# A change to a kernel

A Trainium2 kernel in raw Bass. Each change is traced through the code before it is run; then its result is given, and at the end why.

## The inputs

The reference program's inputs, by name, type and shape:

~~~text
x: float32 [16, 128, 512]
ctx_2048: float32 [16, 128, 512]
L0_attn_Wq: float32 [512, 512]
L0_attn_Wk: float32 [512, 128]
L0_attn_Wv: float32 [512, 128]
L0_attn_Wo: float32 [512, 512]
L0_attn_b_out: float32 [512]
L0_xattn_Wq: float32 [128, 128]
L0_xattn_bq: float32 [128]
L0_xattn_Wk: float32 [128, 128]
L0_xattn_bk: float32 [128]
L0_xattn_Wv: float32 [128, 128]
L0_xattn_bv: float32 [128]
L0_xattn_Wo: float32 [128, 128]
L0_xattn_bo: float32 [128]
L0_ffn_ln1_w: float32 [512]
L0_ffn_ln2_w: float32 [512]
L0_ffn_Wq: float32 [512, 512]
L0_ffn_Wk: float32 [512, 512]
L0_ffn_Wv: float32 [512, 512]
L0_ffn_Wo: float32 [512, 512]
L0_ffn_A: float32 [512, 16]
L0_ffn_B: float32 [16, 2048]
L0_ffn_W_in_base: float32 [2048, 512]
L0_ffn_W_up_base: float32 [2048, 512]
L0_ffn_W_down: float32 [512, 2048]
L1_attn_Wq: float32 [512, 512]
L1_attn_Wk: float32 [512, 512]
L1_attn_Wv: float32 [512, 512]
L1_attn_Wo: float32 [512, 512]
L1_attn_gamma: float32 [32]
L1_attn_beta: float32 [32]
L1_ffn_router_w: float32 [64, 512]
L1_ffn_router_bias: float32 [64]
L1_ffn_gate_w: float32 [64, 128, 512]
L1_ffn_up_w: float32 [64, 128, 512]
L1_ffn_down_w: float32 [64, 512, 128]
L1_ffn_sh_gate_w: float32 [2, 512, 512]
L1_ffn_sh_up_w: float32 [2, 512, 512]
L1_ffn_sh_down_w: float32 [2, 512, 512]
~~~

## The kernel

This version passes the check below. Parts that the changes do not touch are left out, as marked.

~~~python
import concourse.bass as bass
from concourse import mybir
from contextlib import ExitStack
F32 = mybir.dt.float32
BF16 = mybir.dt.bfloat16
F32R = mybir.dt.float32r
U32 = mybir.dt.uint32
ACT = mybir.ActivationFunctionType
ALU = mybir.AluOpType
AX = mybir.AxisListType
P = 128
# ... lines 12 to 18 stand in the diff
    def __enter__(self):
        self.ctx.__enter__()
        return self
# ... lines 22 to 26 left out
    def sb(self, name, shape, dt=F32):
        return self.ctx.enter_context(self.nc.sbuf_tensor(name, shape, dt))
    def ps(self, name, shape, dt=F32):
        return self.ctx.enter_context(self.nc.psum_tensor(name, shape, dt))
    def sem(self, name):
        s = self.nc.alloc_semaphore(name)
        self.sems.append(s)
        return s
def begun(count):
    return not (isinstance(count, int) and count <= 0)
Q_SIX, K_SIX = (0, 1, 2, 0, 1, 0), (0, 0, 0, 1, 1, 2)
def stack_block(stack, b, j, c):
    return stack[bass.ds(b, 1), :, j * c:(j + 1) * c, :].rearrange("o h c t -> (o h) c t")
def cross_attention(nc, tag, H, x_in, q_stack, k_stack, v_rows, x_out, half_d, dt, wo_d=None, bo_d=None):
    C = P // H
    L = 512
    G = 4
    NG = H // G
# ... lines 45 to 68 stand in the diff
        sem, sb = ph.sem, ph.sb
        q_st = sb(f"{tag}_q_st", [P, RING, 2, L], dt)
        k_st = sb(f"{tag}_k_st", [P, RING, 2, L], dt)
        v_raw = sb(f"{tag}_v_raw", [P, 2, KT, P])
        v_aug = sb(f"{tag}_v_aug", [P, NBS, KT, H, 32])
        probs = sb(f"{tag}_probs", [P, 8, L])
        o_raw = sb(f"{tag}_o_raw", [P, 4, L])
        o_all = sb(f"{tag}_o_all", [P, L])
        sums = sb(f"{tag}_sums", [P, QW])
# ... lines 78 to 84 stand in the diff
        x_res = sb(f"{tag}_x_res", [P, 2, L])
        y = sb(f"{tag}_y", [P, L])
        stats = sb(f"{tag}_stats", [P, 6])
# ... lines 88 to 92 left out
        if PROJ:
            wo = sb(f"{tag}_wo", [P, P])
            bo = sb(f"{tag}_bo", [P, 1])
        s1_ps = ph.ps(f"{tag}_s1", [P, 2, 2, L])
        st_ps = ph.ps(f"{tag}_st", [P, BANKS, L])
# ... lines 98 to 111 stand in the diff
            if UNITS // RING > 2:
                with eng.Fori(1, UNITS // RING - 1) as it:
                    body(it, False, False)
            body(UNITS // RING - 1, False, True)
        def unit_exists(u_off, last):
            return not (last and u_off >= RING)
        def rnd_of(it, jb):
            return it * (NBS // 2) + jb // 2
        def batch_back(it, jb, n):
            return (it, jb - n) if jb >= n else (it - 1, NBS + jb - n)
        def st_bank(j, e):
            return (j * EXPS + e) % BANKS
        def to_load(first, jb, n):
            return not (first and jb < n)
        block = nc.Block()
        with block:
            @block.sync
            def _(sp):
                def load_rows(dst, src, it, j, runs):
                    b, g, s = it * NBS + j // NG, j % NG, j % RING
                    for half in range(2):
                        h = g * G + half * 2
                        for row, block, n in runs:
                            r = 64 * half + row
                            sp.dma_start(dst[r:r + n, s, :, :].bitcast(plain),
                                         src[bass.ds(b, 1), h:h + 2, block:block + n, :].rearrange("o i r t -> (o r) i t")
                                         ).then_inc(stack_ld[s], 16)
                def load_q(it, j):
                    load_rows(q_st, q_stack, it, j, Q_RUNS)
                def load_k(it, j):
                    load_rows(k_st, k_stack, it, j, K_RUNS)
                def load_v(b, i):
                    sp.dma_start(v_raw[:, i % 2, :, :],
                                 v_rows[bass.ds(b, 1), :, :].rearrange("o (k p) c -> p (o k) c", p=P)
                                 ).then_inc(v_ld[i % 2], 16)
# ... lines 147 to 166 stand in the diff
                    sp.wait_ge(o_copied, u + 1)
                    sp.sem_inc(passed_sp, 1)
                    sp.dma_start(o_dram[bass.ds(b, 1), g, :, :].rearrange("o p t -> (o p) t"), o_raw[:, j % 4, :]
                                 ).then_inc(o_stored[j % 4], 16)
                load_q(0, 0)
                sp.wait_ge(ones_low, 1)
                sp.wait_ge(ones_high, 1)
# ... lines 174 to 177 left out
                for dst, src in [(minus_half, half_d)] + ([(wo, wo_d), (bo, bo_d)] if PROJ else []):
                    sp.dma_start(dst[:, :], src).then_inc(const_ld, 16)
                sp.wait_ge(ones_low, 2)
                sp.wait_ge(ones_high, 2)
# ... lines 182 to 188 stand in the diff
                        if unit_exists(j + RING - 1, last):
                            if begun((it * RING + j) * KT):
                                sp.wait_ge(av_done, (it * RING + j) * KT)
                                sp.sem_inc(passed_sp, 1)
# ... lines 193 to 196 left out
                        elif not first:
                            store_o(it - 1, RING - 1)
                        if g == 0 and unit_exists(j + NG, last):
                            if begun(b):
# ... lines 201 to 213 stand in the diff
            def _(pe):
                if PROJ:
                    pe.wait_ge(const_ld, 16 * NCONST)
                def scores(it, j, tt, i):
                    s = j % RING
                    u = (it + j // RING) * RING + j % RING
                    if tt == 0 and i == 0:
                        pe.wait_ge(stack_ld[s], STACK_LOADS * (it + j // RING + 1))
                    n = u * (2 * KT) + tt * 2 + i
                    if begun(n - 1):
                        pe.wait_ge(max_done, n - 1)
                    for half in range(2):
                        r = 64 * half
                        mm = nc.tensor.matmul(s1_ps[:, i, half, :], q_st[r:r + ROWS, s, i, tt * P:(tt + 1) * P],
                                              k_st[r:r + ROWS, s, i, :], start=True, stop=True)
                    mm.then_inc(s1_full, 1)
# ... lines 230 to 236 stand in the diff
                            used = next(n for n in range(1, BANKS + 1) if st_bank(RING - 1, EXPS - n) == st_bank(0, e))
                            if begun(u):
                                pe.wait_ge(exp_done, u * EXPS - used + 1)
                        else:
                            pe.wait_ge(exp_done, u * EXPS + e - BANKS + 1)
                        if e == 1 and begun(y_wait):
                            pe.wait_ge(y_done, y_wait)
                        nc.tensor.matmul(st_ps[:, st_bank(j, e), :],
                                         k_st[r:r + ROWS + MP, s, i, st * P:(st + 1) * P],
                                         q_st[r:r + ROWS + MP, s, i, :], start=True, stop=True).then_inc(st_full, 1)
                def values(it, j, st, part):
                    u = it * RING + j
                    queries = slice(part * L // 2, (part + 1) * L // 2)
                    if part == 0:
# ... lines 251 to 254 left out
                        pe.wait_ge(exp_done, u * EXPS + st * 4 + 4)
                    for i in range(2):
                        for half in range(2):
                            h = half * 2 + i
                            mm = nc.tensor.matmul(o_ps[32 * h:32 * h + 32, queries],
                                                  v_aug[:, (j // NG) % NBS, st, (j % NG) * G + h, :],
                                                  probs[:, (st * 4 + i * 2 + half) % 8, queries],
                                                  start=(st == 0 and part == 0), stop=(st == KT - 1),
# ... lines 263 to 293 left out
                for part in range(2):
                    values(UNITS // RING - 1, RING - 1, KT - 1, part)
                if PROJ:
                    project(B - 2, 0, UNITS * EXPS)
                    project(B - 1, 1, UNITS * EXPS)
            @block.scalar
            def _(act):
                def exps(it, j, e):
                    u = it * RING + j
                    step = u * KT + e // 4
                    act.wait_ge(st_full, u * EXPS + e + 1)
                    if e % 4 == 0 and begun(step - 1):
                        act.wait_ge(av_done, step - 1)
                    nc.scalar.activation(probs[:, e % 8, :], st_ps[:, st_bank(j, e), :], ACT.Exp).then_inc(exp_done, 1)
                def copy_o(it, j):
                    u = it * RING + j
                    act.wait_ge(av_done, (u + 1) * KT)
# ... lines 311 to 313 left out
                def body(it, first, last):
                    for j in range(RING):
                        for e in range(EXPS):
                            exps(it, j, e)
                            if e == 3:
                                if j > 0:
                                    copy_o(it, j - 1)
                                elif not first:
                                    copy_o(it - 1, RING - 1)
                rounds(act, body)
                copy_o(UNITS // RING - 1, RING - 1)
# ... lines 325 to 371 stand in the diff
                        dve.wait_ge(recip_stored, 16 * b)
                    nc.vector.reciprocal(recip_small[:, :], sums[:, :]).then_inc(recip_done, 1)
                def add_residual(b, i, rnd, bank):
                    dve.wait_ge(proj_full, b + 1)
                    dve.wait_ge(x_ld[i % 2], 16 * (rnd + 1))
                    if begun(b):
                        dve.wait_ge(x_done, b)
                    nc.vector.scalar_tensor_tensor(out=y[:, :], in0=st_ps[:, bank, :], scalar=bo[:, 0:1],
                                                   in1=x_res[:, i % 2, :], op0=ALU.add, op1=ALU.add
                                                   ).then_inc(y_done, 1)
                def layer_norm(b, step):
                    if step == 0:
                        dve.wait_ge(y_done, b + 1)
                        nc.vector.bn_stats(stats[:, :], y[:, :]).then_inc(ln_step, 1)
                    if step == 1:
                        dve.wait_ge(ln_step, b * 3 + 1)
                        dve.sem_inc(passed_dve, 1)
                        nc.vector.bn_aggr(mv[:, :], stats[:, :]).then_inc(ln_step, 1)
                    if step == 2:
                        dve.wait_ge(ln_step, b * 3 + 2)
                        nc.vector.tensor_scalar(var_eps[:, :], mv[:, 1:2], LN_EPS, None, ALU.add).then_inc(ln_step, 1)
                def finish_norm(b, i):
                    dve.wait_ge(rstd_done, b + 1)
                    if begun(16 * b):
                        dve.wait_ge(x_stored, 16 * b)
                    nc.vector.tensor_scalar(x_new[:, i % 2, :], y[:, :], mv[:, 0:1], rstd[:, 0:1],
                                            ALU.subtract, ALU.mult).then_inc(x_done, 1)
                dve.wait_ge(const_ld, 16 * NCONST)
                for j in range(AHEAD):
# ... lines 401 to 443 stand in the diff
                op.then_inc(v_ones, 1)
                pool.wait_ge(v_ones, 1)
                pool.wait_ge(const_ld, 16 * NCONST)
                def place_v(it, jb):
                    b = it * NBS + jb
                    pool.wait_ge(v_ld[jb % 2], 16 * (it * (NBS // 2) + jb // 2 + 1))
                    if begun((b - NBS + 1) * NG * KT):
                        pool.wait_ge(av_done, (b - NBS + 1) * NG * KT)
                    pool.sem_inc(passed_pool, 1)
                    for kt in range(KT):
                        op = nc.gpsimd.tensor_copy(v_aug[:, jb % NBS, kt, :, 0:C],
                                                   v_raw[:, jb % 2, kt, :].rearrange("p (h c) -> p h c", c=C))
                    op.then_inc(v_placed, 1)
                def gather_o(it, jb):
# ... lines 458 to 463 left out
                    pool.sem_inc(passed_pool, 1)
                    pool.dma_start(sums[:, :], o_dram[bass.ds(b, 1), :, :, :].rearrange(
                        "o g (h r) (k w) -> (o g h) r k w", r=32, w=QW)[:, C, :, :]).then_inc(sums_moved, 16)
                    if begun(b):
                        pool.wait_ge(o_normed, b)
# ... lines 469 to 475 stand in the diff
                                   ).then_inc(recip_stored, 16)
                    pool.wait_ge(recip_stored, 16 * (b + 1))
                    src = recip_dram[bass.ds(b, 1), :, :].rearrange("o (h k) w -> (o h) (k w)", h=H)
# ... lines 479 to 484 stand in the diff
                        if begun(b):
                            pool.wait_ge(proj_full, b)
                    elif begun(b):
                        pool.wait_ge(y_done, b)
                    nc.gpsimd.tensor_tensor(o_norm[:, :], o_all[:, :], recip[:, :], ALU.mult).then_inc(o_normed, 1)
                    if not PROJ:
                        pool.wait_ge(o_normed, b + 1)
                        pool.wait_ge(x_ld[i % 2], 16 * (rnd + 1))
# ... lines 493 to 498 stand in the diff
                                            ).then_inc(rstd_done, 1)
                def store_x(b, i):
                    pool.wait_ge(x_done, b + 1)
# ... lines 502 to 532 stand in the diff
                pool.wait_ge(x_stored, 16 * B)
def prepare(nc, tag, kind, H, q_parts, k_parts, x_in, ctx_in=None, v_out=None, w=None, perm_d=None,
            cos_d=None, sin_d=None, bias_d=None, v_bias_d=None):
    L = 512
    C = P // H
    KC = P if kind == "gqa" else L
    W = L + KC
    DK = D // P
    STORED = 48 if kind == "gqa" else 32
    with Phase(nc) as ph:
        sem, sb = ph.sem, ph.sb
# ... lines 544 to 567 left out
        whole = sb(f"{tag}_whole", [P, 2, W])
        if kind == "gqa":
            rest = sb(f"{tag}_rest", [P, 2, W])
# ... lines 571 to 598 left out
        with nc.Block() as block:
            @block.sync
            def _(sp):
                for dst, src in consts:
                    if len(dst.shape) == 3:
                        sp.dma_start(dst[:, :, :], src).then_inc(const_ld, 16)
                    else:
                        sp.dma_start(dst[:, :], src).then_inc(const_ld, 16)
                def store(b, i):
# ... lines 608 to 616 left out
                    if kind == "gqa":
                        for out, c0, n in ((q_parts, 0, L), (k_parts, L, KC)):
                            for p in range(3):
                                dst = out[bass.ds(b, 1), p * C:(p + 1) * C, :].rearrange("o c (h t) -> (o h) c t", t=n)
                                sp.dma_start(dst, part[:, i, p, c0:c0 + n]).then_inc(stored[i], 16)
# ... lines 622 to 634 left out
            def _(pe):
                pe.wait_ge(const_ld, 16 * len(consts))
                def project(b, i):
# ... lines 638 to 640 left out
                    if kind == "gqa":
                        for f in range(5):
                            for dk in range(DK):
                                lhs = wq[:, dk, f * P:(f + 1) * P] if f < 4 else wk[:, dk, :]
                                dst = qk_ps[:, 0, f * P:(f + 1) * P] if f < 4 else qk_ps[:, 1, 0:P]
# ... lines 646 to 683 left out
            def _(act):
# ... lines 685 to 696 left out
                def first(b, i):
# ... lines 698 to 713 left out
                def second(b, i):
# ... lines 715 to 717 left out
                    nc.scalar.activation(part[:, i, 0, :], whole[:, i, :], ACT.Copy).then_inc(part1, 1)
                    if kind == "gqa":
                        act.wait_ge(rest_done, b + 1)
                        nc.scalar.activation(part[:, i, 1, :], rest[:, i, :], ACT.Copy).then_inc(part2, 1)
# ... lines 722 to 737 left out
            def _(dve):
# ... lines 739 to 744 left out
                def rope(b, i):
                    dve.wait_ge(swapped, b + 1)
                    nc.vector.tensor_tensor(times_sin[:, i, :], sw_ps[:, i, :, :].rearrange("p a t -> p (a t)")[:, 0:W],
                                            sin[:, :], ALU.mult).then_inc(sin_done, 1)
# ... lines 749 to 754 left out
                def subtract(b, i):
# ... lines 756 to 774 left out
            def _(pool):
                pool.wait_ge(const_ld, 16 * len(consts))
                def cosines(b, i):
# ... lines 778 to 780 left out
                    nc.gpsimd.tensor_tensor(times_cos[:, i, :], raw[:, i, :], cos[:, :], ALU.mult).then_inc(cos_done, 1)
# ... lines 782 to 803 left out
def causal_gqa(nc, tag, H, x_in, q_parts, k_parts, v_rows, x_out, ident_d, sel_o_d, sel_s_d,
               half_d, ident_bf_d, mask_d, mask_t_d, wo_d, bo_d):
    C = P // H
    I = 4
    L = I * P
    G = 4
    NG = H // G
    UNITS = B * NG
    RING = 8
    NBS = RING // NG
    AHEAD = NG + 1
    MROW, MPARTS = 96, 3
    NCONST = 9
    with Phase(nc) as ph:
        sem, sb = ph.sem, ph.sb
        q_st = sb(f"{tag}_q_st", [P, RING, G, L], BF16)
# ... lines 820 to 824 left out
        maxes = sb(f"{tag}_maxes", [P, 2, H * I])
        m_neg = sb(f"{tag}_m_neg", [H * I, P])
        m_rest = sb(f"{tag}_m_rest", [H * I, P])
        m_parts = sb(f"{tag}_m_parts", [H * I, 2, MPARTS, P], BF16)
# ... lines 829 to 847 left out
        s1_ps = ph.ps(f"{tag}_s1", [P, 2, L])
# ... lines 849 to 853 left out
        passed_pool = sem(f"{tag}_passed_pool")
# ... lines 855 to 862 left out
        max_done = sem(f"{tag}_max_done")
        st_full = sem(f"{tag}_st_full")
# ... lines 865 to 873 left out
        m_step = sem(f"{tag}_m_step")
        m_ld = sem(f"{tag}_m_ld")
        y_done = sem(f"{tag}_y_done")
        ln_step = sem(f"{tag}_ln_step")
        rstd_done = sem(f"{tag}_rstd_done")
        x_done = sem(f"{tag}_x_done")
        x_stored = [sem(f"{tag}_x_stored{i}") for i in range(2)]
# ... lines 881 to 885 left out
        def unit_exists(u_off, last):
            return not (last and u_off >= RING)
        with nc.Block() as block:
            @block.sync
            def _(sp):
                for dst, src in ((ident, ident_d), (sel_o, sel_o_d), (sel_s, sel_s_d), (minus_half, half_d),
                                 (ident_bf, ident_bf_d), (mask, mask_d), (mask_t, mask_t_d), (bo, bo_d)):
                    sp.dma_start(dst[:, :], src).then_inc(const_ld, 16)
                sp.dma_start(wo[:, :, :], wo_d).then_inc(const_ld, 16)
                def load_stack(it, j):
# ... lines 896 to 899 left out
                    row = 0
# ... lines 901 to 914 left out
                def send_max(b, j0):
                    sp.wait_ge(m_step, (b + 1) * 5)
                    s0 = j0 % RING
                    for p in range(MPARTS):
                        dst = q_st[MROW + p:MROW + p + 1, s0:s0 + NG, :, :].rearrange("p u h t -> p (u h t)")
                        sp.dma_start(dst, m_parts[:, (j0 // NG) % 2, p, :]).then_inc(m_ld, 16)
# ... lines 921 to 945 left out
            def _(pe):
                pe.wait_ge(const_ld, 16 * NCONST)
                def scores(it, j, h):
# ... lines 949 to 952 left out
                    if begun(n - 1):
                        pe.wait_ge(max_done, n - 1)
# ... lines 955 to 963 left out
                def scores_t(it, j, pair):
                    s, u = j % RING, it * RING + j
                    if pair == 0:
                        pe.wait_ge(m_ld, 16 * MPARTS * (it * NBS + j // NG + 1))
# ... lines 968 to 978 left out
                    mm.then_inc(st_full, 1)
# ... lines 980 to 1026 left out
                def body(it, first, last):
                    for j in range(RING):
                        b, jb, g = it * NBS + j // NG, j // NG, j % NG
                        finish = not (first and jb == 0)
                        more = unit_exists(j - g + NG, last)
# ... lines 1032 to 1094 left out
            def _(dve):
# ... lines 1096 to 1109 left out
                def split_max(b, i, steps):
# ... lines 1111 to 1146 left out
                def layer_norm(b, steps):
# ... lines 1148 to 1163 left out
                def finish_norm(b, i, rnd):
                    dve.wait_ge(rstd_done, b + 1)
                    if begun(16 * rnd):
                        dve.wait_ge(x_stored[i % 2], 16 * rnd)
                    nc.vector.tensor_scalar(x_new[:, i % 2, :], y[:, :], mv[:, 0:1], rstd[:, 0:1],
                                            ALU.subtract, ALU.mult).then_inc(x_done, 1)
# ... lines 1170 to 1174 left out
                def rnd_of(it, jb):
                    return it * (NBS // 2) + jb // 2
                def body(it, first, last):
                    for j in range(RING):
                        b, jb, g = it * NBS + j // NG, j // NG, j % NG
                        finish = not (first and jb == 0)
                        more = unit_exists(j - g + NG, last)
# ... lines 1182 to 1213 left out
            def _(pool):
# ... lines 1215 to 1217 left out
                def place_v(it, jb):
                    b = it * NBS + jb
                    pool.wait_ge(v_ld[jb % 2], 16 * (it * (NBS // 2) + jb // 2 + 1))
                    if begun((b - NBS + 1) * NG):
                        pool.wait_ge(av_done, (b - NBS + 1) * NG)
                    pool.sem_inc(passed_pool, 1)
                    nc.gpsimd.tensor_copy(v_aug[:, jb % NBS, :, 0:C],
                                          v_raw[:, jb % 2, :].rearrange("p (h c) -> p h c", c=C)
                                          ).then_inc(v_placed, 1)
# ... lines 1227 to 1232 left out
                def power(b, i):
                    pool.wait_ge(ln_step, (b + 1) * 3)
                    nc.gpsimd.tensor_tensor(rstd[:, :], var_eps[:, :], minus_half[:, :], ALU.pow
                                            ).then_inc(rstd_done, 1)
                    pool.wait_ge(x_done, b + 1)
                    pool.dma_start(x_out[bass.ds(b, 1), :, :].rearrange("o p t -> p (o t)"),
                                   x_new[:, i % 2, :]).then_inc(x_stored[i % 2], 16)
                place_v(0, 0)
                def rnd_of(it, jb):
                    return it * (NBS // 2) + jb // 2
                def body(it, first, last):
                    for jb in range(NBS):
# ... lines 1245 to 1249 left out
                        if not (first and jb == 0):
                            pit, pj = (it, jb - 1) if jb else (it - 1, NBS - 1)
# ... lines 1252 to 1261 left out
HEADS, HD = 16, 32
# ... lines 1263 to 1274 left out
def gate_attention(nc, tag, x_in, h_t_out, mod_out, wq_d, wk_d, wv_d, wo_d, a_d, ln_d, ident_d, half_d,
# ... lines 1276 to 1279 left out
    AHEAD = 5
    BLOCKS = 2 * DK
    with Phase(nc) as ph:
        sem, sb = ph.sem, ph.sb
# ... lines 1284 to 1309 left out
        maxes = sb(f"{tag}_maxes", [P, 2, HEADS])
        m_neg = sb(f"{tag}_m_neg", [HEADS, P])
        m_rest = sb(f"{tag}_m_rest", [HEADS, P])
        m_parts = sb(f"{tag}_m_parts", [HEADS, 3, P], BF16)
# ... lines 1314 to 1343 left out
        with nc.Block() as block:
            @block.sync
            def _(sp):
# ... lines 1347 to 1353 left out
                def send_max(b):
                    sp.wait_ge(m_step, 5 * (b + 1))
                    for p in range(3):
                        sp.dma_start(m_row[p:P:HD, b % 2, :], m_parts[:, p, :]).then_inc(m_ld, 16)
# ... lines 1358 to 1633 left out
            def _(dve):
# ... lines 1635 to 1647 left out
                def take_x(n):
                    dve.wait_ge(tr_full, n + 1)
                    src = proj_ps[:, 1, :].rearrange("p (f t) -> p f t", f=DK)
# ... lines 1651 to 1673 left out
                def split_max(b):
# ... lines 1675 to 1687 left out
                def normalize(b):
                    dve.wait_ge(sums_full, b + 1)
                    if b > 0:
                        dve.wait_ge(o_normed, b)
                    nc.vector.reciprocal(recip[:, :], misc_ps[:, :]).then_inc(recip_done, 1)
                    dve.wait_ge(recip_done, b + 1)
                    if b > 0:
                        dve.wait_ge(mod_full, b)
                    nc.vector.tensor_tensor(o_norm[:, :], o_ps[:, :], recip[:, :], ALU.mult).then_inc(o_normed, 1)
# ... lines 1697 to 1738 left out
def squared_attention(nc, tag, x_in, x_out, wq_d, wk_d, wv_d, wo_d, gamma_d, beta_d, beta_col_d, ident_d, keep_t_d,
                      eps_sum_d, head_of_d, half_d, q_parts, q_scale, q_heads):
    N = 4 * P
    AHEAD = 5
    BLOCKS = 2 * DK
    NG = DK * HEADS
    with Phase(nc) as ph:
        sem, sb = ph.sem, ph.sb
# ... lines 1747 to 1784 left out
        rest = sb(f"{tag}_rest", [P, D])
# ... lines 1786 to 1794 left out
        x_stored = [sem(f"{tag}_x_stored{i}") for i in range(2)]
# ... lines 1796 to 1816 left out
        with nc.Block() as block:
# ... lines 1818 to 2100 left out
            def _(dve):
# ... lines 2102 to 2156 left out
                def normalize(b):
# ... lines 2158 to 2170 left out
                def layer_norm(b):
                    dve.wait_ge(proj_full, b + 1)
                    dve.wait_ge(res_ld[b % 2], b // 2 * 16 + 16)
                    if b > 0:
                        dve.wait_ge(x_done, b)
                    nc.vector.tensor_tensor(y[:, :], out_bank(b), x_res[:, b % 2, :], ALU.add).then_inc(y_done, 1)
                    dve.wait_ge(y_done, b + 1)
                    nc.vector.bn_stats(stats[:, :], y[:, :]).then_inc(ln_step, 1)
                    dve.wait_ge(ln_step, b * 3 + 1)
                    nc.vector.bn_aggr(mv[:, :], stats[:, :]).then_inc(ln_step, 1)
                    dve.wait_ge(ln_step, b * 3 + 2)
                    nc.vector.tensor_scalar(var_eps[:, :], mv[:, 1:2], LN_EPS, None, ALU.add).then_inc(ln_step, 1)
                def finish_norm(b):
                    dve.wait_ge(rstd_done, b + 1)
                    if b >= 2:
                        dve.wait_ge(x_stored[b % 2], b // 2 * 16)
                        dve.wait_ge(scaled_done, b - 1)
                        dve.wait_ge(high_done, b - 1)
                    nc.vector.tensor_scalar(x_new[:, b % 2, :], y[:, :], mv[:, 0:1], rstd[:, 0:1],
                                            ALU.subtract, ALU.mult).then_inc(x_done, 1)
# ... lines 2191 to 2224 left out
            def _(pool):
# ... lines 2226 to 2234 left out
                def power(b):
                    pool.wait_ge(ln_step, b * 3 + 3)
                    nc.gpsimd.tensor_tensor(rstd[:, :], var_eps[:, :], minus_half[:, :], ALU.pow).then_inc(rstd_done, 1)
                def split(b):
# ... lines 2239 to 2267 left out
GROUPS = B // TOK
TOPK = 4
RING = 4
def feed_forward(nc, tag, NF, h_t_in, x_in, x_out, w_in_d, w_up_d, w_down_d, half_d, mod_in=None, a_d=None,
# ... lines 2272 to 2277 left out
    with Phase(nc) as ph:
        sem, sb = ph.sem, ph.sb
# ... lines 2280 to 2305 left out
        if SPLIT:
            ctx = sb(f"{tag}_ctx", [P, D])
            rest = sb(f"{tag}_rest", [P, D])
# ... lines 2309 to 2317 left out
        passed_pool = sem(f"{tag}_passed_pool")
# ... lines 2319 to 2329 left out
        STEPS = GROUPS * NF
# ... lines 2331 to 2345 left out
        with nc.Block() as block:
# ... lines 2347 to 2383 left out
            def _(pe):
# ... lines 2385 to 2393 left out
                def project(bank, which, n, i, more):
                    last = (w_hi, h_lo)
# ... lines 2396 to 2595 left out
                def power(n):
                    pool.wait_ge(ln_step, n * 3 + 3)
                    nc.gpsimd.tensor_tensor(rstd[:, :], var_eps[:, :], minus_half[:, :], ALU.pow
                                            ).then_inc(rstd_done, 1)
# ... lines 2600 to 2629 left out
def mixture(nc, tag, x_in, out, y_mid, table, y_rows, rw_d, rbias_d, ident_d, before_d, ones_d, iota_d, trash_d,
            token_d, zero_d, w_gate_d, w_up_d, w_down_d, e_gate_d, e_up_d, e_down_d, half_d):
    NF = 8
    STEPS = GROUPS * NF
# ... lines 2634 to 2641 left out
        sem, sb = ph.sem, ph.sb
# ... lines 2643 to 2738 left out
        rows_done, ln_step, rstd_done, x_done = [sem(f"{tag}_{n}") for n in (
            "rows_done ln_step rstd_done x_done").split()]
# ... lines 2741 to 2825 left out
                def transpose(b):
                    pe.wait_ge(x0_ld[b % TOK], ring(b, TOK))
                    if b >= 2:
                        pe.wait_ge(h_hi_done, b - 1)
                    for dk in range(DK):
                        mm = nc.tensor.transpose(gate_ps[:, b % 2, dk * P:(dk + 1) * P],
                                                 x[:, b % TOK, dk * P:(dk + 1) * P], ident[:, :])
                    mm.then_inc(t_full, 1)
# ... lines 2834 to 3172 left out
                def normalize(n, a):
                    nc.vector.bn_stats(stats[:, :], a).then_inc(ln_step, 1)
                    dve.wait_ge(ln_step, n * 3 + 1)
                    nc.vector.bn_aggr(mv[:, :], stats[:, :]).then_inc(ln_step, 1)
                    dve.wait_ge(ln_step, n * 3 + 2)
                    nc.vector.tensor_scalar(var_eps[:, :], mv[:, 1:2], LN_EPS, None, ALU.add).then_inc(ln_step, 1)
                    dve.wait_ge(rstd_done, n + 1)
                    if n >= 2:
                        dve.wait_ge(stored[n % 2], 16 * (n // 2))
                    else:
                        dve.wait_ge(zero_stored, 16)
                    nc.vector.tensor_scalar(x_new[:, n % 2, :], a, mv[:, 0:1], rstd[:, 0:1],
                                            ALU.subtract, ALU.mult).then_inc(x_done, 1)
# ... lines 3186 to 3265 left out
                def power(n):
                    pool.wait_ge(ln_step, n * 3 + 3)
                    nc.gpsimd.tensor_tensor(rstd[:, :], var_eps[:, :], minus_half[:, :], ALU.pow
                                            ).then_inc(rstd_done, 1)
# ... lines 3270 to 3415 left out
~~~

## The check

Each version is built for the chip and then run in the instruction-level simulator with its race detector on. The run must end, and the outputs must be finite and agree with the reference within bounds. A version can fail by a data race, a semaphore race, a deadlock, NaN or inf, wrong values, a read of memory that it has not written, or a refusal by the build. The simulator fills memory that was never written with NaN and refuses most reads of bytes that still belong to an earlier tile.

## Change 1, to the kernel above

~~~diff
--- before.py
+++ after.py
@@ -12,7 +12,7 @@
 B = 16
 D = 512
 LN_EPS = 1e-5
-TWO_ONES = 1.0 + 2.0 ** -9 - 2.0 ** -16
+TWO_MINUS_ONES = -(1.0 + 0xBF80 / 2 ** 23)
 class Phase:
     def __init__(self, nc):
         self.nc, self.ctx, self.sems = nc, ExitStack(), []
@@ -45,24 +45,24 @@
     UNITS = B * NG
     RING = 8
     NBS = RING // NG
-    AHEAD = NG + 2
+    AHEAD = 3 if dt == BF16 else 2
     KT = L // P
     ROWS = 48
     MP = 3 if dt == BF16 else 2
-    STEPS = 2 * MP - 1
+    STEPS = 2 * MP - 2
     Q_RUNS = ((0, 0, ROWS),) if dt == BF16 else ((0, 0, 2 * C), (2 * C, 0, C))
     K_RUNS = ((0, 0, ROWS),) if dt == BF16 else ((0, 0, C), (C, 0, 2 * C))
     STACK_LOADS = 32 * (len(Q_RUNS) + len(K_RUNS))
-    ONES = TWO_ONES if dt == BF16 else 1.0
+    MINUS = TWO_MINUS_ONES if dt == BF16 else -1.0
     PROJ = wo_d is not None
-    LAG = 2 if PROJ else 1
+    LAG = 2
     QB = P // H
     QW = L // QB
-    RW = NG * 2 * KT
+    RW = 2 * KT
     BANKS = 3
     EXPS = 4 * KT
     plain = BF16 if dt == BF16 else F32
-    m_dram = nc.dram_tensor(f"{tag}_m_dram", (B, P, MP, 64), plain).ap()
+    m_dram = nc.dram_tensor(f"{tag}_m_dram", (UNITS, P, MP, 64), plain).ap()
     o_dram = nc.dram_tensor(f"{tag}_o_dram", (B, NG, P, L), F32).ap()
     recip_dram = nc.dram_tensor(f"{tag}_recip_dram", (B, P, QW), F32).ap()
     with Phase(nc) as ph:
@@ -78,7 +78,7 @@
         recip_small = sb(f"{tag}_recip_small", [P, QW])
         recip = sb(f"{tag}_recip", [P, L])
         maxes = sb(f"{tag}_maxes", [P, 2, 64])
-        m_t = sb(f"{tag}_m_t", [P, 64])
+        m_t = sb(f"{tag}_m_t", [P, 2, 64])
         m_rest = sb(f"{tag}_m_rest", [P, 64])
         m_parts = sb(f"{tag}_m_parts", [P, 2, MP, 64], dt)
         o_norm = sb(f"{tag}_o_norm", [P, L])
@@ -98,14 +98,15 @@
         o_ps = ph.ps(f"{tag}_o", [P, L])
         names = ("const_ld passed_dve passed_pool passed_sp ones_low ones_high maxes_zero v_ones v_placed s1_full max_done st_full "
                  "exp_done av_done o_copied o_moved sums_moved recip_done recip_stored recip_moved o_normed proj_full "
-                 "m_step m_stored m_ld y_done ln_step rstd_done x_done x_stored").split()
+                 "m_turned m_step m_ld y_done ln_step rstd_done x_done x_stored").split()
         (const_ld, passed_dve, passed_pool, passed_sp, ones_low, ones_high, maxes_zero, v_ones, v_placed, s1_full, max_done, st_full,
          exp_done, av_done, o_copied, o_moved, sums_moved, recip_done, recip_stored, recip_moved, o_normed, proj_full,
-         m_step, m_stored, m_ld, y_done, ln_step, rstd_done, x_done, x_stored) = [sem(f"{tag}_{n}") for n in names]
+         m_turned, m_step, m_ld, y_done, ln_step, rstd_done, x_done, x_stored) = [sem(f"{tag}_{n}") for n in names]
         stack_ld = [sem(f"{tag}_stack_ld{i}") for i in range(RING)]
         v_ld = [sem(f"{tag}_v_ld{i}") for i in range(2)]
         x_ld = [sem(f"{tag}_x_ld{i}") for i in range(2)]
         o_stored = [sem(f"{tag}_o_stored{i}") for i in range(4)]
+        m_stored = [sem(f"{tag}_m_stored{i}") for i in range(2)]
         NCONST = 1 + 2 * PROJ
         def rounds(eng, body):
             body(0, True, False)
@@ -147,20 +148,16 @@
                 def load_x(b, i):
                     sp.dma_start(x_res[:, i % 2, :], x_in[bass.ds(b, 1), :, :].rearrange("o p t -> p (o t)")
                                  ).then_inc(x_ld[i % 2], 16)
-                def send_max(b, j0):
-                    sp.wait_ge(m_step, (b + 1) * STEPS)
-                    sp.sem_inc(passed_sp, 1)
-                    sp.dma_start(m_dram[bass.ds(b, 1), :, :, :].rearrange("o p m c -> p (o m) c"),
-                                 m_parts[:, (j0 // NG) % 2, :, :].bitcast(plain)).then_inc(m_stored, 16)
-                    s0 = j0 % RING
-                    sp.wait_ge(m_stored, 16 * (b + 1))
+                def send_max(it, j):
+                    u = it * RING + j
+                    sp.wait_ge(m_stored[j % 2], 16 * (it * (RING // 2) + j // 2 + 1))
                     sp.sem_inc(passed_sp, 1)
                     for half in range(2):
                         for m in range(MP):
-                            src = m_dram[bass.ds(b, 1), :, m, 32 * half:32 * half + 32].rearrange(
+                            src = m_dram[bass.ds(u, 1), :, m, 32 * half:32 * half + 32].rearrange(
                                 "o (a r) c -> (o r) a c", a=4)
                             row = 64 * half + ROWS + m
-                            dst = q_st[row:row + 1, s0:s0 + NG, :, :].bitcast(plain).rearrange("p u h t -> p (u h t)")
+                            dst = q_st[row:row + 1, j % RING, :, :].bitcast(plain).rearrange("p h t -> p (h t)")
                             sp.dma_start(dst, src[0:RW, :, :]).then_inc(m_ld, 16)
                 def store_o(it, j):
                     b, g, u = it * NBS + j // NG, j % NG, it * RING + j
@@ -182,7 +179,8 @@
                 for j in range(2, RING - 1):
                     load_q(0, j)
                     load_k(0, j)
-                send_max(0, 0)
+                for j in range(AHEAD - 1):
+                    send_max(0, j)
                 def body(it, first, last):
                     for j in range(RING):
                         b, jb, g = it * NBS + j // NG, j // NG, j % NG
@@ -201,13 +199,13 @@
                                 sp.wait_ge(v_placed, b)
                                 sp.sem_inc(passed_sp, 1)
                             load_v(b + 1, jb + 1)
-                        if g == LAG - 1:
+                        if g == PROJ:
                             if begun(b - 1):
                                 sp.wait_ge(y_done, b - 1)
                                 sp.sem_inc(passed_sp, 1)
                             load_x(b, jb)
-                        if g == NG - 2 and unit_exists(j + 2, last):
-                            send_max(b + 1, j + 2)
+                        if unit_exists(j + AHEAD - 1, last):
+                            send_max(it, j + AHEAD - 1)
                 rounds(sp, body)
                 store_o(UNITS // RING - 1, RING - 1)
             @block.tensor
@@ -230,7 +228,7 @@
                 def scores_t(it, j, st, i, y_wait):
                     s, u = j % RING, it * RING + j
                     if st == 0 and i == 0:
-                        pe.wait_ge(m_ld, 32 * MP * (it * NBS + j // NG + 1))
+                        pe.wait_ge(m_ld, 32 * MP * (u + 1))
                     for half in range(2):
                         e, r = st * 4 + i * 2 + half, 64 * half
                         if j == 0 and e < BANKS:
@@ -325,47 +323,25 @@
             @block.vector
             def _(dve):
                 k_flat = k_st[:, :, :, :].rearrange("p u h t -> p u (h t)")
-                nc.vector.memset(k_flat[32:64, 0:2, :].bitcast(F32), ONES).then_inc(ones_low, 1)
-                nc.vector.memset(k_flat[32:64, 2:RING, :].bitcast(F32), ONES).then_inc(ones_low, 1)
+                nc.vector.memset(k_flat[32:64, 0:2, :].bitcast(F32), MINUS).then_inc(ones_low, 1)
+                nc.vector.memset(k_flat[32:64, 2:RING, :].bitcast(F32), MINUS).then_inc(ones_low, 1)
                 nc.vector.memset(maxes[:, :, :], 0.0).then_inc(maxes_zero, 1)
                 dve.wait_ge(maxes_zero, 1)
                 def row_max(it, j, tt, i):
                     u = (it + j // RING) * RING + j % RING
                     n = u * (2 * KT) + tt * 2 + i
-                    jb, g = j // NG, j % NG
-                    if tt == 0 and i == 0 and g == 0:
-                        b = it * NBS + jb
-                        if begun(b - 1):
-                            dve.wait_ge(m_step, (b - 2) * STEPS + 1)
+                    if tt == 0 and i == 0 and begun(u - 1):
+                        dve.wait_ge(m_turned, u - 1)
                     dve.wait_ge(s1_full, n + 1)
-                    c = (g * 2 + i) * KT + tt
-                    nc.vector.tensor_reduce(maxes[:, jb % 2, :].rearrange("p (h r) -> p h r", h=2)[:, :, c],
-                                            s1_ps[:, i, :, :], AX.X, ALU.max).then_inc(max_done, 1)
-                def split_max(b, i, steps):
-                    out = m_parts[:, i % 2, :, :]
-                    for step in steps:
-                        if step == 0:
-                            dve.wait_ge(max_done, (b + 1) * NG * 2 * KT)
-                            if begun(b):
-                                dve.wait_ge(m_step, b * STEPS)
-                            nc.vector.transpose(m_t[:, :], maxes[:, i % 2, :]).then_inc(m_step, 1)
-                        if step == 1:
-                            dve.wait_ge(m_step, b * STEPS + 1)
-                            if begun(b - 1):
-                                dve.wait_ge(m_stored, 16 * (b - 1))
-                            nc.vector.tensor_scalar(out[:, 0, :], m_t[:, :], -1.0, None, ALU.mult).then_inc(m_step, 1)
-                        if step == 2:
-                            dve.wait_ge(m_step, b * STEPS + 2)
-                            rest = m_rest[:, :] if MP == 3 else out[:, 1, :]
-                            nc.vector.scalar_tensor_tensor(out=rest, in0=m_t[:, :], scalar=-1.0, in1=out[:, 0, :],
-                                                           op0=ALU.mult, op1=ALU.subtract).then_inc(m_step, 1)
-                        if step == 3:
-                            dve.wait_ge(m_step, b * STEPS + 3)
-                            nc.vector.tensor_copy(out[:, 1, :], m_rest[:, :]).then_inc(m_step, 1)
-                        if step == 4:
-                            dve.wait_ge(m_step, b * STEPS + 4)
-                            nc.vector.tensor_tensor(out[:, 2, :], m_rest[:, :], out[:, 1, :], ALU.subtract
-                                                    ).then_inc(m_step, 1)
+                    nc.vector.tensor_reduce(
+                        maxes[:, j % 2, :].rearrange("p (h r) -> p h r", h=2)[:, :, i * KT + tt], s1_ps[:, i, :, :],
+                        AX.X, ALU.max).then_inc(max_done, 1)
+                def turn_max(it, j):
+                    u = (it + j // RING) * RING + j % RING
+                    dve.wait_ge(max_done, 2 * KT * (u + 1))
+                    if begun(u - 1):
+                        dve.wait_ge(m_step, (u - 1) * STEPS)
+                    nc.vector.transpose(m_t[:, j % 2, :], maxes[:, j % 2, :]).then_inc(m_turned, 1)
                 def reciprocals(b):
                     dve.wait_ge(sums_moved, 16 * (b + 1))
                     if begun(b):
@@ -401,43 +377,43 @@
                     for tt in range(KT):
                         for i in range(2):
                             row_max(0, j, tt, i)
-                            if j == NG and tt == 0:
-                                split_max(0, 0, range(STEPS) if i == 0 else ())
-                SPLIT_AT = ((0, 1), (2, 3), (4,)) if MP == 3 else ((0, 1), (2,), ())
+                    turn_max(0, j)
                 def body(it, first, last):
                     for j in range(RING):
                         b, jb, g = it * NBS + j // NG, j // NG, j % NG
                         finish = to_load(first, jb, 1)
                         normed = to_load(first, jb, LAG)
-                        more = unit_exists(j - g + NG, last)
                         back_it, back_jb = batch_back(it, jb, LAG)
                         for k in range(2 * KT):
                             if PROJ and normed and g == 1 and k == 0:
                                 add_residual(b - LAG, jb - LAG, rnd_of(back_it, back_jb), st_bank(j - 1, EXPS - 2))
                             if unit_exists(j + AHEAD, last):
                                 row_max(it, j + AHEAD, k // 2, k % 2)
-                            if more and g == NG - 2 and k < 3:
-                                split_max(b + 1, jb + 1, SPLIT_AT[k])
-                            if normed and g == NG - 1 and k < 3:
-                                layer_norm(b - LAG, k)
-                            if finish and g == 1 and k == (3 if PROJ else 5):
+                            if normed and g == PROJ and 0 < k < 4:
+                                layer_norm(b - LAG, k - 1)
+                            if normed and g == 1 and k == (7 if PROJ else 2):
+                                finish_norm(b - LAG, jb - LAG)
+                            if finish and g == 1 and k == (4 if PROJ else 6):
                                 reciprocals(b - 1)
-                            if normed and g == NG - 1 and k == 6:
-                                finish_norm(b - LAG, jb - LAG)
+                        if unit_exists(j + AHEAD, last):
+                            turn_max(it, j + AHEAD)
                 rounds(dve, body)
+                if not PROJ:
+                    for step in range(3):
+                        layer_norm(B - 2, step)
+                    finish_norm(B - 2, B - 2)
                 reciprocals(B - 1)
-                for n in range(LAG):
-                    b = B - LAG + n
+                for b in range(B - 2 if PROJ else B - 1, B):
                     if PROJ:
-                        add_residual(b, b, B // 2 - 1, n)
+                        add_residual(b, b, B // 2 - 1, b - B + 2)
                     for step in range(3):
                         layer_norm(b, step)
                     finish_norm(b, b)
             @block.gpsimd
             def _(pool):
                 k_flat = k_st[:, :, :, :].rearrange("p u h t -> p u (h t)")
-                nc.gpsimd.memset(k_flat[96:128, 0:2, :].bitcast(F32), ONES).then_inc(ones_high, 1)
-                nc.gpsimd.memset(k_flat[96:128, 2:RING, :].bitcast(F32), ONES).then_inc(ones_high, 1)
+                nc.gpsimd.memset(k_flat[96:128, 0:2, :].bitcast(F32), MINUS).then_inc(ones_high, 1)
+                nc.gpsimd.memset(k_flat[96:128, 2:RING, :].bitcast(F32), MINUS).then_inc(ones_high, 1)
                 pool.wait_ge(ones_high, 2)
                 for c in range(NBS):
                     op = nc.gpsimd.memset(v_aug[:, c, :, :, :], 1.0)
@@ -469,7 +445,7 @@
                     pool.sem_inc(passed_pool, 1)
                     pool.dma_start(o_all[:, :], o_dram[bass.ds(b, 1), :, :, :].rearrange(
                         "o g (h r) t -> (o g h) r t", r=32)[:, 0:C, :]).then_inc(o_moved, 16)
-                def normalize(b, i, rnd):
+                def spread_recip(b):
                     pool.wait_ge(recip_done, b + 1)
                     pool.sem_inc(passed_pool, 1)
                     pool.dma_start(recip_dram[bass.ds(b, 1), :, :].rearrange("o p w -> (o p) w"), recip_small[:, :]
@@ -479,6 +455,7 @@
                     src = bass.AP(src.tensor, src.offset, [list(src.ap[0]), [0, C]] + [list(a) for a in src.ap[1:]])
                     pool.sem_inc(passed_pool, 1)
                     pool.dma_start(recip[:, :], src).then_inc(recip_moved, 16)
+                def normalize(b, i, rnd):
                     pool.wait_ge(recip_moved, 16 * (b + 1))
                     pool.wait_ge(o_moved, 16 * (b + 1))
                     if PROJ:
@@ -493,6 +470,29 @@
                         if begun(b):
                             pool.wait_ge(x_done, b)
                         nc.gpsimd.tensor_tensor(y[:, :], o_norm[:, :], x_res[:, i % 2, :], ALU.add).then_inc(y_done, 1)
+                def split_max(it, j):
+                    u = it * RING + j
+                    out, whole = m_parts[:, j % 2, :, :], m_t[:, j % 2, :]
+                    pool.wait_ge(m_turned, u + 1)
+                    if begun(u - 1):
+                        pool.wait_ge(m_ld, 32 * MP * (u - 1))
+                    pool.sem_inc(passed_pool, 1)
+                    nc.gpsimd.tensor_copy(out[:, 0, :], whole).then_inc(m_step, 1)
+                    pool.wait_ge(m_step, u * STEPS + 1)
+                    pool.sem_inc(passed_pool, 1)
+                    rest = m_rest[:, :] if MP == 3 else out[:, 1, :]
+                    nc.gpsimd.tensor_tensor(rest, whole, out[:, 0, :], ALU.subtract).then_inc(m_step, 1)
+                    if MP == 3:
+                        pool.wait_ge(m_step, u * STEPS + 2)
+                        pool.sem_inc(passed_pool, 1)
+                        nc.gpsimd.tensor_copy(out[:, 1, :], rest).then_inc(m_step, 1)
+                        pool.wait_ge(m_step, u * STEPS + 3)
+                        pool.sem_inc(passed_pool, 1)
+                        nc.gpsimd.tensor_tensor(out[:, 2, :], rest, out[:, 1, :], ALU.subtract).then_inc(m_step, 1)
+                    pool.wait_ge(m_step, (u + 1) * STEPS)
+                    pool.sem_inc(passed_pool, 1)
+                    pool.dma_start(m_dram[bass.ds(u, 1), :, :, :].rearrange("o p m c -> p (o m) c"),
+                                   out.bitcast(plain)).then_inc(m_stored[j % 2], 16)
                 def power(b):
                     pool.wait_ge(ln_step, (b + 1) * 3)
                     nc.gpsimd.tensor_tensor(rstd[:, :], var_eps[:, :], minus_half[:, :], ALU.pow
@@ -502,31 +502,43 @@
                     pool.sem_inc(passed_pool, 1)
                     pool.dma_start(x_out[bass.ds(b, 1), :, :].rearrange("o p t -> p (o t)"),
                                    x_new[:, i % 2, :]).then_inc(x_stored, 16)
+                split_max(0, 0)
                 place_v(0, 0)
+                for j in range(1, AHEAD - 1):
+                    split_max(0, j)
                 def body(it, first, last):
-                    for jb in range(NBS):
-                        b = it * NBS + jb
-                        if not (last and jb == NBS - 1):
-                            if jb == NBS - 1:
-                                place_v(it + 1, 0)
-                            else:
-                                place_v(it, jb + 1)
-                        if to_load(first, jb, 1):
-                            pit, pjb = batch_back(it, jb, 1)
+                    for j in range(RING):
+                        b, jb, g = it * NBS + j // NG, j // NG, j % NG
+                        finish = to_load(first, jb, 1)
+                        normed = to_load(first, jb, LAG)
+                        pit, pjb = batch_back(it, jb, 1)
+                        back_it, back_jb = batch_back(it, jb, LAG)
+                        if unit_exists(j + AHEAD - 1, last):
+                            split_max(it, j + AHEAD - 1)
+                        if g == 0:
+                            if not (last and jb == NBS - 1):
+                                place_v(it + (jb + 1) // NBS, (jb + 1) % NBS)
+                            if PROJ and normed:
+                                normalize(b - 2, jb - 2, rnd_of(back_it, back_jb))
+                            if not PROJ and normed:
+                                power(b - 2)
+                        if finish and g == (0 if PROJ else 1):
                             gather_o(pit, pjb)
-                            if PROJ and to_load(first, jb, 2):
-                                power(b - 2)
-                            normalize(b - 1, jb + 1, rnd_of(pit, pjb))
-                            if not PROJ:
-                                power(b - 1)
-                                store_x(b - 1, jb + 1)
-                            elif to_load(first, jb, 2):
-                                store_x(b - 2, jb)
+                        if g == 1 and PROJ and normed:
+                            power(b - 2)
+                        if finish and g == (1 if PROJ else 2):
+                            spread_recip(b - 1)
+                        if g == 1 and normed:
+                            store_x(b - 2, jb)
+                        if finish and not PROJ and g == NG - 1:
+                            normalize(b - 1, jb - 1, rnd_of(pit, pjb))
                 rounds(pool, body)
+                if PROJ:
+                    normalize(B - 2, B - 2, B // 2 - 1)
+                power(B - 2)
                 gather_o(UNITS // RING - 1, NBS - 1)
-                if PROJ:
-                    power(B - 2)
-                    store_x(B - 2, 0)
+                store_x(B - 2, 0)
+                spread_recip(B - 1)
                 normalize(B - 1, B - 1, B // 2 - 1)
                 power(B - 1)
                 store_x(B - 1, B - 1)
~~~

### Trace

1. The hunks, in order.
 - The constant becomes `TWO_MINUS_ONES`.
 - `AHEAD` is 3 or 2, `STEPS` is 4 or 2, `LAG` is 2, `RW` is 8, and `m_dram` gets one entry per unit.
 - `m_t` gets two slots.
 - `m_turned` is added and `m_stored` becomes two semaphores.
 - `send_max` runs per unit and waits on `m_stored[j % 2]`. The prelude sends `AHEAD - 1` units and the body sends unit `j + AHEAD - 1`.
 - The condition on `load_x` is rewritten as `g == PROJ`.
 - `scores_t` waits on `m_ld` for 32·MP·(u+1).
 - Vector: `MINUS` memsets, per-unit `row_max`, `turn_max`, a moved layer norm and a new tail.
 - GpSimd: `MINUS` memsets, `spread_recip` cut out of `normalize`, a new `split_max`, and a new body and tail.

2. Constant. -(1 + 0xBF80/2^23) has fp32 bits 0xBF800000 + 0xBF80 = 0xBF80BF80, which is two bf16 values of -1.0. Before, the rows held +1 and the maxima were negated; now the maxima are positive and the rows hold -1. The product keeps its sign.

3. Layout. `row_max` writes column `i * KT + tt`, 0 to 7, in each 32-column half. The Trainium skill describes the Vector transpose as independent 32×32 blocks, so row 32a+r, column 32·half+c of `m_t` holds the maximum of query partition 32a+c. The source `"o (a r) c -> (o r) a c"` cut to 8 rows gives 8·4·32 = 1024 elements in (i, tt, a, c) order. The destination row is 2·512 = 1024. Counts and order agree.

4. Slot reuse on Vector. `row_max` for unit u waits `m_turned` ≥ u-1, so the transpose of unit u-2 has released `maxes`. `turn_max` waits `max_done` ≥ 8(u+1) and `m_step` ≥ (u-1)·STEPS, so the split of u-2 has read `m_t`. With MP = 3 the split makes 4 increments, with MP = 2 it makes 2; both equal `STEPS`. At u = 0 and 1 `begun` drops the wait, correctly.

5. The new GpSimd split. All its operands are in SBUF, which is legal for GpSimd. Each later step waits on the previous `m_step` value, and the store waits `(u + 1) * STEPS`. `m_rest` is rewritten only after that wait.

6. Can one `m_ld` hold two sends? For MP = 3 the prelude issues `send_max(0, 0)` and `send_max(0, 1)`. The second waits only for `m_stored[1]`, and the split of unit 1 has no `m_ld` wait because `begun(0)` is false. The twelve DMAs can overlap. `scores_t` of unit 0 waits for 96, but 192 increments may be in flight. The Trainium skill says completion is not FIFO per issuing engine, and warns that two DMAs in flight on one semaphore can satisfy a wait early. So this wait can be met by unit 1's increments while part of unit 0 is missing. That is a possible semaphore race, dependent on completion order. The wait inside `split_max` has the same exposure.

7. `q_st` row overwrite. `send_max` of unit u+2 writes slot (u+2) % 8, last read by unit u-6. SP has already waited `av_done` ≥ u·KT in the same trip for the stack load, which covers it, or in the final round an earlier trip did.

8. Steady state without projection. `normalize(b - 1)` at `g == NG - 1` requires NG of at least 4 to follow `spread_recip` at g = 2; with 48 rows in six blocks C = 8, H = 16, NG = 4. In batch b, `power(b - 2)` at g = 0 needs `layer_norm(b - 2)` at g = 0, k = 1 to 3, which needs `y_done` ≥ b-1 from `normalize` in batch b-1. `finish_norm` at g = 1 then serves `store_x`. No cycle.

9. Steady state with projection. At g = 0 GpSimd runs `normalize(b - 2)` and `gather_o` of b-1; at g = 1 it runs `power(b - 2)`, `spread_recip(b - 1)` and `store_x`. Vector at g = 1 does `add_residual` at k = 0, layer norm at k = 1 to 3, and `reciprocals(b - 1)` at k = 4. The gather comes before the power, and the reciprocals come after the layer norm, so both engines agree. The unseen `project` call sits between and is not judged.

10. Is `recip` overwritten early? `gather_o` of b-1 carries `pool.wait_ge(o_normed, b)` with its own b, so `normalize` of the earlier batch has finished reading before `spread_recip` issues.

11. Tail without projection, B = 16. GpSimd runs `power(14)`, the gather of 15, `store_x(14)`, `spread_recip(15)`. Vector runs `layer_norm(14)`, `finish_norm(14)`, but the latter needs `rstd_done` from `power(14)`, which needs only those layer-norm steps. Then `reciprocals(15)`. No cycle.

12. Tail with projection. In the rounds the Vector layer norm reaches b - LAG = 13 when b = 15, so batch 14 is left for the tail. There Vector runs `reciprocals(B - 1)` first, since the early block is under `if not PROJ`. It begins with `dve.wait_ge(sums_moved, 16 * (b + 1))`, that is 256. Only afterwards does `for b in range(B - 2 if PROJ else B - 1, B)` run `add_residual(14)` and `layer_norm(14)`.

13. GpSimd's tail is `normalize(B - 2, ...)`, then `power(B - 2)`, then the gather of batch 15. `power(14)` waits `ln_step` ≥ 45; the rounds leave it at 14·3 = 42. The last three come from `layer_norm(14)`. `sums_moved` stands at 240 after fifteen gathers; its last 16 come from the gather behind `power(14)`. Could another place raise either? `sums_moved` is incremented only in `gather_o`, whose body calls end at batch 14, and `ln_step` only in `layer_norm`. So Vector waits on GpSimd for 256 and GpSimd waits on Vector for 45. Each producer lies behind the other's wait in program order. The removed tail called `gather_o` before `power(B - 2)`, which kept the two apart.

14. Weighing. The tail cycle is met on every schedule of an instance with `wo_d`, an instance the `PROJ` branches exist for. The `m_ld` mixing is real but depends on completions overlapping; it could be reported earlier if the detector sees it. The certain fault ranks first: the run is expected to stop in the projected tail, Vector at `sums_moved` 256 and GpSimd at `ln_step` 45.

Verdict before the run: it deadlocks (chance of passing: 3 in 100).

### Result

The version failed with a semaphore race.

~~~text
SemaphoreRace: SP (I-4399) increments semaphore 124:c0_m_ld from 64 to 80 and is not ordered after PE (I-5216)'s wait for it >= 64, which can be met by SP (I-4384) (incremented it to 16), SP (I-4385) (incremented it to 32), SP (I-4386) (incremented it to 48), SP (I-4387) (incremented it to 64) and also by SP (I-4385) (incremented it to 32), SP (I-4386) (incremented it to 48), SP (I-4387) (incremented it to 64) and this update: on hardware the wait may pass after either.
~~~

## Trying a fix

Step 6 found it. In the message `MP` is 2: 64 is unit 0's target, and I-4399 is likely unit 1's first send. `send_max` must await earlier `m_ld` increments, keeping one count for every reader. Steps 12 and 13's tail cycle is mended by an earlier gather.

~~~diff
--- before.py
+++ after.py
@@ -152,4 +152,6 @@
                     u = it * RING + j
                     sp.wait_ge(m_stored[j % 2], 16 * (it * (RING // 2) + j // 2 + 1))
+                    if begun(u):
+                        sp.wait_ge(m_ld, 32 * MP * u)
                     sp.sem_inc(passed_sp, 1)
                     for half in range(2):
@@ -536,6 +538,6 @@
                 if PROJ:
                     normalize(B - 2, B - 2, B // 2 - 1)
+                gather_o(UNITS // RING - 1, NBS - 1)
                 power(B - 2)
-                gather_o(UNITS // RING - 1, NBS - 1)
                 store_x(B - 2, 0)
                 spread_recip(B - 1)
~~~

Each unit's increments now follow a wait for all earlier ones, so the waits in `scores_t` and `split_max` count only their own units and those before. The new wait needs only DMAs already issued, so it adds no cycle. In the tail `sums_moved` reaches 256 before GpSimd waits for `ln_step` 45; the gather needs only `normalize(14)`, already issued. Left-out waits in `gather_o` and the `project` calls, or another race hidden by the first, remain the risk. Chance of passing: 76 in 100.

The patched version passed the check.

The pass confirms that the race is gone; the patched version was not run on a chip. The added wait cures it but gives up overlap between two units' sends. No run tested the tail hunk alone. The forecast's "reaches 256 before GpSimd waits" is wrong: the gather is issued first but may land later. It also does not need "only `normalize(14)`": it reads batch 15's stored outputs, and its waits are likely in left-out lines.

## Why change 1 failed

The rule is in the message and the Trainium skill's DMA page: two DMAs in flight on one semaphore can satisfy a wait before the first has landed. Before the change, the send of batch 1 followed a split that Vector reached after the first `row_max` of its body. In this instance the split's last step came after the second `row_max`, which likely held the send behind the tensor engine's wait, though the order there rests on left-out lines. A chip could let the tensor engine read maximum rows of `q_st` that have not arrived; not run.

The trace in hindsight. Step 6 found the race and the right rule. Step 14 ranked it below the tail cycle because it "depends on completions overlapping". The message objects to what may meet the wait, so unordered increments at unit 0 are met long before batch 15's tail.

Step 6 worked only MP = 3, two prelude sends and a count of 96. The failing instance waits for 64, where the second send is in the body.

Step 8 took C = 8 and NG = 4 from six blocks. That fits bf16 only. Otherwise `Q_RUNS` covers 3C rows, and `ROWS = 48` gives C = 16, H = 8, NG = 2. The unprojected `spread_recip` at g == 2 would then never run in the loop, so c0 likely has projection.

The cycle of steps 12 and 13 follows from the printed order but no run showed it.

To carry over. When a change sends DMAs per unit instead of per batch on one counting semaphore, check for each wait that the next unit's increments cannot be issued until that wait has passed, or until the increments it counts have landed. An unordered increment at the first unit ranks ahead of a deadlock in the tail.
